# A change to a kernel

A Trainium2 kernel in raw Bass. Each change is traced through the code before it is run; then its result is given, and at the end why.

## The inputs

From the reference program:

~~~python
kernel_name = 'mk_gnn_ffn_d4_gnn_r8_38f386'
~~~

The reference program's inputs, by name, type and shape:

~~~text
x: float32 [6250, 256]
src: int32 [100000]
dst: int32 [100000]
edge_weight: float32 [100000]
L0_ffn_gate_w: float32 [256, 8]
L0_ffn_gate_b: float32 [8]
L0_ffn_w1: float32 [8, 256, 1024]
L0_ffn_b1: float32 [8, 1024]
L0_ffn_w2: float32 [8, 1024, 256]
L0_ffn_b2: float32 [8, 256]
L1_gnn_W: float32 [256, 256]
L1_gnn_a_left: float32 [8, 32]
L1_gnn_a_right: float32 [8, 32]
L1_ffn_weight: float32 [256, 256]
L1_ffn_bias: float32 [256]
L2_gnn_W: float32 [256, 256]
L2_gnn_b: float32 [256]
L2_gnn_bn_w: float32 [256]
L2_gnn_bn_b: float32 [256]
L2_ffn_gate_w: float32 [256, 8]
L2_ffn_gate_b: float32 [8]
L2_ffn_W1: float32 [8, 256, 512]
L2_ffn_b1: float32 [8, 512]
L2_ffn_W2: float32 [8, 512, 256]
L2_ffn_b2: float32 [8, 256]
L3_gnn_W_gcn: float32 [256, 64]
L3_gnn_b_gcn: float32 [64]
L3_gnn_g0: float32 [64]
L3_gnn_beta0: float32 [64]
L3_gnn_W1: float32 [64, 256]
L3_gnn_a_src1: float32 [4, 64]
L3_gnn_a_dst1: float32 [4, 64]
L3_gnn_b1: float32 [256]
L3_gnn_g1: float32 [256]
L3_gnn_beta1: float32 [256]
L3_gnn_W2: float32 [256, 256]
L3_gnn_a_src2: float32 [4, 64]
L3_gnn_a_dst2: float32 [4, 64]
L3_gnn_b2: float32 [256]
L3_gnn_g2: float32 [256]
L3_gnn_beta2: float32 [256]
L3_ffn_Wg: float32 [256, 8]
L3_ffn_bg: float32 [8]
L3_ffn_W1: float32 [8, 256, 512]
L3_ffn_b1: float32 [8, 512]
L3_ffn_W2: float32 [8, 512, 256]
L3_ffn_b2: float32 [8, 256]
~~~

## The kernel

This version passes the check below. Parts that the changes do not touch are left out, as marked.

~~~python
import numpy as np
import concourse.bass as bass
from concourse import mybir
from contextlib import ExitStack
F32 = mybir.dt.float32
BF16 = mybir.dt.bfloat16
I32 = mybir.dt.int32
ALU = mybir.AluOpType
ACT = mybir.ActivationFunctionType
AX = mybir.AxisListType
DVE, PE, ACTE, SPE = mybir.EngineType.DVE, mybir.EngineType.PE, mybir.EngineType.Activation, mybir.EngineType.SP
P = 128
N_NODES, D, N_EDGES = 6250, 256, 100000
# ... lines 14 to 17 left out
J = 14
CH = P * J
NC = -(-N_EDGES // CH)
# ... lines 21 to 25 left out
HELP_EVERY, HELP_SLOT = 4, 1
HELP_FIRST = HELP_EVERY + HELP_SLOT
HELPED = range(HELP_FIRST, NC - 1, HELP_EVERY)
HELP_LOAD = 16
# ... lines 30 to 41 left out
    def sb(self, name, shape, dt=F32):
        return self.stack.enter_context(self.nc.sbuf_tensor(f"{self.name}_{name}", shape, dt))
    def ps(self, name, shape, dt=F32):
        return self.stack.enter_context(self.nc.psum_tensor(f"{self.name}_{name}", shape, dt))
    def sem(self, name):
        self.sems.append(self.nc.alloc_semaphore(f"{self.name}_{name}"))
        return self.sems[-1]
class Chain:
    def __init__(self, eng, sem, base=0):
        self.eng, self.sem, self.base, self.n = eng, sem, base, 0
    def do(self, ins, wait=True):
        ins.then_inc(self.sem, 1)
        self.n += 1
        if wait:
            self.eng.wait_ge(self.sem, self.base + self.n)
# ... lines 57 to 63 left out
    return bass.AP(tensor=ap.tensor, offset=offset, ap=[list(d) for d in dims])
def registers(nc, engine, values, most, waited):
    if waited:
        _, loaded = nc.values_load_multi_w_load_instructions(values, engines=(engine,), min_val=0, max_val=most)
    else:
        _, loaded = nc.values_load_multi_w_load_instructions(values, engines=(engine,), min_val=0, max_val=most,
                                                             skip_runtime_bounds_check_because="the program has made them itself, in this range")
    return loaded
# ... lines 72 to 92 left out
class EdgeTables:
    BLOCKS = NC // 2
    def __init__(self, nc, g, ph, spare):
# ... lines 96 to 120 left out
        (self.blank, self.d_in, self.s_in, self.help_in, self.no_src, self.rs_done, self.ops, self.rs_t, self.rs_ready, self.hot, self.hot_used,
         self.hist_done, self.hist_ready, self.off_done, self.below_done, self.kept, self.numbers, self.listed, self.looked_up, self.low_ready, self.next_done,
         self.stored, self.tri_ready, self.firsts, self.first_done, self.cast) = (
            ph.sem(n) for n in ("edges_blank", "d_in", "s_in", "help_in", "no_src", "rs_done", "ops", "rs_t", "rs_ready", "hot", "hot_used",
                                "hist_done", "hist_ready", "off_done", "below_done", "kept", "numbers", "listed", "looked_up", "low_ready", "next_done",
                                "edges_stored", "tri_ready", "firsts", "first_done", "cast"))
    def load(self, sp):
        g, around = self.g, self.around
        dst, src, full = g.dst_dram, g.src_dram, NC - 1
        e0 = full * CH
        sp.wait_ge(self.blank, 2)
        sp.dma_start(around[:, 1:full, :], dram_view(dst, CH - 1, [[J, P], [CH, full - 1], [1, J + 2]])).then_inc(self.d_in, 16)
        sp.dma_start(around[1:P, 0, :], dram_view(dst, J - 1, [[J, P - 1], [1, J + 2]])).then_inc(self.d_in, 16)
        sp.dma_start(around[0:1, 0, 1:J + 2], dram_view(dst, 0, [[J, 1], [1, J + 1]])).then_inc(self.d_in, 16)
        sp.dma_start(around[0:LP, full, :], dram_view(dst, e0 - 1, [[J, LP], [1, J + 2]])).then_inc(self.d_in, 16)
        sp.dma_start(around[LP:LP + 1, full, 0:LR + 1], dram_view(dst, e0 + LP * J - 1, [[J, 1], [1, LR + 1]])).then_inc(self.d_in, 16)
        sp.wait_ge(self.no_src, 1)
        sp.dma_start(g.src_idx[:, 0:full * J].rearrange("p (c j) -> p c j", j=J),
                     dram_view(src, 0, [[J, P], [CH, full], [1, J]])).then_inc(self.s_in, 16)
        sp.dma_start(g.src_idx[0:LP, full * J:NC * J], dram_view(src, e0, [[J, LP], [1, J]])).then_inc(self.s_in, 16)
        sp.dma_start(g.src_idx[LP:LP + 1, full * J:full * J + LR], dram_view(src, e0 + LP * J, [[J, 1], [1, LR]])).then_inc(self.s_in, 16)
        sp.dma_start(dram_view(g.help_dram, 0, [[P, len(HELPED)], [1, P], [1, 1]]), dram_view(src, HELP_FIRST * CH + J - 1, [[HELP_EVERY * CH, len(HELPED)], [J, P], [1, 1]]), allow_slow_non_contiguous=True).then_inc(self.help_in, 16)
        sp.wait_ge(self.cast, 1)
        sp.dma_start(g.dst_blocks.rearrange("(p c) j -> p (c j)", p=P), self.dstf[:, :]).then_inc(self.kept, 16)
    def store(self, sp):
# ... lines 146 to 148 left out
        sp.wait_ge(self.help_in, 16)
# ... lines 150 to 305 left out
    def turn(self, pe):
        pe.wait_ge(self.hist_ready, 2)
        self.nc.tensor.transpose(self.p_below, self.below[:, :], self.g.ident[0:NT, 0:NT]).then_inc(self.below_done, 1)
# ... lines 309 to 321 left out
    sb = lambda n, s, d=F32: nc.keep.enter_context(nc.sbuf_tensor(n, s, d))
# ... lines 323 to 341 left out
    g.help_dram = dr("help_dram", [1, len(HELPED) * P], I32)
    g.filled = nc.alloc_semaphore("filled")
    return g
R = 4
# ... lines 346 to 373 left out
class GroupNorms:
    def __init__(self, nc, g, ph, tag="g"):
# ... lines 376 to 380 left out
        self.first, self.second = Chain(dv, self.varied), Chain(dv, self.fitted)
# ... lines 382 to 403 left out
    def wait_fit(self, eng, n):
        eng.wait_ge(self.fitted, 2 * (n + 1))
# ... lines 406 to 416 left out
class Products:
# ... lines 418 to 425 left out
    def scalar(self, ac):
# ... lines 427 to 429 left out
        def normalise(i, s):
# ... lines 431 to 433 left out
            else:
                f = self.g.agg[:, bass.ds(i, 1), 0:self.kb * kp].rearrange("p a d -> p (a d)")
# ... lines 436 to 441 left out
    def tensor(self, pe, rhs):
# ... lines 443 to 445 left out
        def turn(i, s):
            pe.wait_ge(self.normal, i + 3)
            pe.wait_ge(self.copied, i + 1)
            if kp < P:
                pe.nop(nofuse=True)
            for b in range(kb):
                last = nc.tensor.transpose(self.p_x[s][0:kp, b, :], self.xn[:, s, b * kp:(b + 1) * kp], self.g.ident[:, :])
            last.then_inc(self.turned, 1)
# ... lines 454 to 459 left out
        ahead(pe, NT, turn, multiply)
def ahead_of_all(n, first, second):
    first(0, 0)
    for i in range(n):
        if i + 1 < n:
            first(i + 1, (i + 1) % 2)
        second(i, i % 2)
LAG = 4
class FedProducts(Products):
# ... lines 469 to 471 left out
    def scalar(self, ac, before=None, behind=None):
# ... lines 473 to 493 left out
    def tensor(self, pe, rhs):
        nc = self.nc
        def turn(i, s):
            pe.wait_ge(self.normal, i + 1)
            if i >= 2:
                pe.wait_ge(self.copied, i - 1)
            for b in range(2):
                last = nc.tensor.transpose(self.p_x[s][:, b, :], self.xn[:, s, b * P:(b + 1) * P], self.g.ident[:, :])
            last.then_inc(self.turned, 1)
# ... lines 503 to 509 left out
        ahead_of_all(NT, turn, multiply)
class Combining:
    NB = 3
    def __init__(self, nc, g, ph, weights):
# ... lines 514 to 517 left out
        self.used = ph.sem("used")
        self.got = [ph.sem(f"got{s}") for s in range(self.NB)]
    def load(self, sp, n):
        if n >= self.NB:
            sp.wait_ge(self.used, self.K * GROUP * (n - self.NB + 1))
        for k in range(self.K):
            at = k * NP + n * GROUP * P
            sp.dma_start(self.row[:, n % self.NB, k, :, :], self.g.back[at:at + GROUP * P, :].rearrange("(t p) d -> p t d", p=P)).then_inc(self.got[n % self.NB], 16)
    def add(self, dv, n, u, k):
        V, i = self.nc.vector, n * GROUP + u
        if u == 0 and k == 0:
            dv.wait_ge(self.got[n % self.NB], 16 * self.K * (n // self.NB + 1))
        if k:
            dv.wait_ge(self.used, self.K * i + k)
        x, row = self.g.x[:, i, :], self.row[:, n % self.NB, k, u, :]
        if self.weights[k] is None:
            V.tensor_tensor(x, x, row, ALU.add).then_inc(self.used, 1)
        else:
            V.scalar_tensor_tensor(out=x, in0=row, scalar=self.weights[k][:, i:i + 1], in1=x, op0=ALU.mult, op1=ALU.add).then_inc(self.used, 1)
    def take_stats(self, dv, n, u):
        dv.wait_ge(self.used, self.K * (n * GROUP + u + 1))
# ... lines 539 to 563 left out
def gat_table(nc, g, name, w, a_left, a_right, heads, din, out_in, table, inject, from_x, weights=None):
    H, C, KB = heads, D // heads, -(-din // P)
    kp = min(din, P)
    cols = D + 3 * H
    with Phase(nc, name) as ph:
# ... lines 569 to 590 left out
        def in_groups(eng, body):
# ... lines 592 to 597 left out
            with eng.Fori(1, NG // 2) as i:
# ... lines 599 to 602 left out
        with nc.Block() as block:
            @block.sync
            def _(sp):
# ... lines 606 to 609 left out
                if fed:
                    for n in range(3):
                        feed.load(sp, n)
                def store(n, s):
                    if fed and n + 3 < NG:
                        feed.load(sp, n + 3)
                    sp.wait_ge(prod.taken, GROUP * n + GROUP + ahead_by)
                    sp.dma_start(table[bass.ds(n * GROUP * P, GROUP * P), :].rearrange("(t p) d -> p t d", p=P), row[:, s, :, 0:D + H]).then_inc(stored[s], 16)
# ... lines 618 to 625 left out
            def _(gp):
                nc.gpsimd.iota(who[:, :, :], [[P, 2], [-C, H]], base=0, channel_multiplier=1).then_inc(seq, 1)
                def scatter(n, s):
                    if not (isinstance(n, int) and n < 2):
                        gp.wait_ge(scattered[s], 16 * GROUP * ((n - s) // 2))
                    nc.gpsimd.tensor_copy(idx[:, s, :], g.first_edge[:, bass.ds(n * GROUP, GROUP)]).then_inc(idx_ready, 1)
# ... lines 632 to 641 left out
            def _(dv):
# ... lines 643 to 668 left out
                def room(n, s):
                    if not (isinstance(n, int) and n < 2):
# ... lines 671 to 706 left out
ATT = ("sides", "left", "forward", "carry_old", "carry", "blocked", "old", "merged", "backward", "carry_back", "blocked_back", "maximum",
# ... lines 708 to 710 left out
assert 16 % R == 0
def gather_pass(nc, g, name, table, width, heads=0, inject=None, begun=False):
    H = heads
# ... lines 714 to 716 left out
    n_att = len(ATT)
    step = {n: k + 1 for k, n in enumerate(ATT)}
    with Phase(nc, name) as ph:
        rows = ph.sb("rows", [P, R, J, W])
        hot = ph.sb("hot", [P, J, P])
        more_hot, more_near = ph.sb("more_hot", [P, 2, P]), ph.sb("more_near", [P, J])
        win = ph.sb("win", [P, W])
        moved = ph.sb("moved", [P, 2, 2 * P])
        base = ph.sb("base", [P, NT + 1])
        base_i = ph.sb("base_i", [P, NT + 1], I32)
        bank = lambda n: ph.ps(n, [P, 512])
        p_win = bank("p_win")
        p_out = [bank(f"p_out{k}") for k in range(2)]
        seq, setup_v, squared, halves, used, copied, placed, shifted, added = (
            ph.sem(n) for n in ("seq", "setup_v", "squared", "halves", "used", "copied", "placed", "shifted", "added"))
        more_near_ready, more_parts, more_used, more_copied, more_shifted, more_added = (
            ph.sem(n) for n in ("more_near_ready", "more_parts", "more_used", "more_copied", "more_shifted", "more_added"))
# ... lines 734 to 741 stand in the diff
            B = R if H == 4 else R // 2
            inj = ph.sb("inj", [P, 2, B, J, Q])
            reset = ph.sb("reset", [Q, 2, B, 2, P])
            a, b, m = ph.sb("a", [P, Q, J]), ph.sb("b", [P, H, J]), ph.sb("m", [P, H, J])
            fifth, z_top = ph.sb("fifth", [P, 3 * HJ + H]), ph.sb("z_top", [P, HJ + H])
            e = fifth[:, 0:2 * HJ + H]
            old = ph.sb("old", [1, H])
            carry = ph.sb("carry", [Q, R, P + 1])
            back = ph.sb("back", [H, P + 1])
            resets_f, resets_b = ph.sb("resets_f", [P, Q, J]), ph.sb("resets_b", [P, H, J])
            fold, minus = ph.sb("fold", [1, H]), ph.sb("minus", [1, H])
            p_turn, p_f, p_w, p_v, p_z = (bank(n) for n in ("p_turn", "p_f", "p_w", "p_v", "p_z"))
            p_1, p_3, p_2, p_4 = p_turn[0:Q, 0:P], p_turn[0:H, P:2 * P], p_turn[:, 2 * P:2 * P + Q], p_turn[:, 2 * P + Q:2 * P + Q + H]
            flat_v, flat_a = p_v[:, 0:Q * J], p_v[:, Q * J:2 * Q * J]
            v, most = (t.rearrange("p (q j) -> p q j", q=Q) for t in (flat_v, flat_a))
            z = p_z[:, 0:3 * HJ + H]
            weight = p_w[:, 0:HJ].rearrange("p (j h) -> p j h", h=H)
            att, weighed, turned, exped, factor, scaled, spread = (
                ph.sem(n) for n in ("att", "weighed", "turned", "exped", "factor", "scaled", "spread"))
            side = [ph.sem(f"side{s}") for s in range(2)]
        def turns(eng, body):
            for c in range(R):
                body(c, c)
            length = 2 * R if H else R
            with eng.Fori(0, (NC - 2 * R) // length) as i:
                for k in range(R, R + length):
                    body(length * i + k, k)
            for c in range(NC - R, NC):
                body(c, c)
        slot = lambda k: k // B % 2
        assert NC % (2 * R) == 0 and J % 2 == 0
        first_of = lambda c: isinstance(c, int) and c == 0
        last_of = lambda c: isinstance(c, int) and c == NC - 1
        def info(engine, c, k, n):
            return registers(nc, engine, g.chunk_info[0:1, bass.ds(c, 1), k:k + n].rearrange("p a k -> p (a k)"), NT - 1 if engine == DVE else P, waited=False)
# ... lines 777 to 789 stand in the diff
                def load(b, s):
                    chunks = bass.ds(b * B, B)
                    sp.dma_start(inj[:, s, :, :, :].rearrange("p c j q -> p (c j q)"),
# ... lines 793 to 825 stand in the diff
                for c in range(NC):
                    s = c % R
                    if c >= R:
                        gp.wait_ge(used, 2 * (c - R) + 4)
                    for j in range(J - 1 if c in helped else J):
                        at = c * J + j
                        gp.indirect_dma_start(rows[:, s, j, 0:width + H], None, table, bass.IndirectOffsetOnAxis(g.src_idx[:, at:at + 1], 0)).then_inc(got[s], 16)
            @block.vector
            def _(dv):
                V = nc.vector
                once = Chain(dv, setup_v)
                dv.wait_ge(seq, 1)
                once.do(V.tensor_copy(base[:, :], base_i[:, :]))
                once.do(V.memset(g.agg_wide[:, NT if begun else 0:, 0:W], 0.0))
                V.sem_inc(added, 2)
                V.sem_inc(more_added, 1)
                if H:
                    V.sem_inc(scaled, 2)
                    once.do(V.memset(p_z[:, :], 0.0))
                    once.do(V.memset(carry[:, R - 1, P:P + 1], -BIG))
# ... lines 846 to 848 left out
                def attention(c, k):
                    s = k % R
# ... lines 851 to 855 left out
                    edges = bass.ds(c * J, J)
# ... lines 857 to 859 left out
                    def start():
                        dv.wait_ge(side[slot(k)], 32 * (c // (2 * B) + 1) if isinstance(c, int) else 16 // B * (c - k) + 32 * (k // (2 * B) + 1))
                        do("sides", V.tensor_copy(v, inj[:, slot(k), k % B, :, :].rearrange("p j q -> p q j")))
# ... lines 863 to 866 left out
                        do("carry_old", V.tensor_copy(carry[:, s, 0:1], carry[:, (s - 1) % R, P:P + 1]))
# ... lines 868 to 897 left out
                def weighted(c, s, half):
                    dv.wait_ge(exped, 3 * c + 3)
                    js = slice(half * HALF, (half + 1) * HALF)
                    x = rows[:, s, js, 0:width].rearrange("p j (h c) -> p j h c", h=H)
                    V.tensor_tensor(x, x, weight[:, js, :].unsqueeze(3).to_broadcast([P, HALF, H, C]), ALU.mult).then_inc(weighed, 1)
                def add(c, tile):
                    dv.wait_ge(shifted, c + 1)
                    for k in range(2):
                        into = g.agg_wide[:, bass.ds(tile + k, 1), 0:W].rearrange("p a w -> p (a w)")
                        V.tensor_tensor(into, into, p_out[k][:, 0:W], ALU.add).then_inc(added, 1)
                    dv.wait_ge(added, 2 * c + 4)
                def keep(c, tile):
                    dv.wait_ge(factor, c + 1)
                    kept = g.agg[:, bass.ds(tile, 1), 0:D].rearrange("p a (h c) -> p (a h) c", h=H)
                    V.tensor_tensor(kept, kept, p_f[:, 0:H].unsqueeze(2).to_broadcast([P, H, C]), ALU.mult).then_inc(scaled, 1)
                    kept = g.agg[:, bass.ds(tile, 1), D:D + Q].rearrange("p a (b h) -> p (a b) h", h=H)
                    V.tensor_tensor(kept, kept, p_f[:, 0:H].unsqueeze(1).to_broadcast([P, 2, H]), ALU.mult).then_inc(scaled, 1)
                    dv.wait_ge(scaled, 2 * c + 4)
                def further(c, tile, more):
                    dv.nop(nofuse=True)
                    with dv.If(0 < more):
                        before = earlier(DVE, c)
                        with dv.Fori(0, more) as r:
                            k = nc.s_assert_within(tile + 1 + r, 1, NT - 1, skip_runtime_bounds_check_because="the loop ends at the chunk's last tile")
                            q = before + r
                            V.tensor_scalar(more_near[:, :], g.near[:, bass.ds(c * J, J)], base[:, bass.ds(r + 1, 1)], None, ALU.subtract).then_inc(more_near_ready, 1)
# ... lines 924 to 931 left out
                            for u in range(2):
                                into = g.agg_wide[:, bass.ds(k + u, 1), 0:W].rearrange("p a w -> p (a w)")
# ... lines 934 to 936 left out
                def turn(c, k):
                    s = k % R
                    dv.nop(nofuse=True)
                    tile_before, tile, more = info(DVE, c, 0, 3)
                    ahead_of = H and not last_of(c)
                    if ahead_of:
                        start, carried, backward, carried_back, exponents = attention(c + 1, k + 1)
                        start()
                    if H:
                        weighted(c, s, 0)
                    if ahead_of:
                        carried()
                    if not first_of(c):
                        add(c - 1, tile_before)
                    if H:
                        keep(c, tile)
                    if ahead_of:
                        backward()
                    if H:
                        weighted(c, s, 1)
                    further(c, tile, more)
                    dv.nop(nofuse=True)
                    if ahead_of:
                        carried_back()
                        exponents()
# ... lines 962 to 964 left out
                turns(dv, turn)
# ... lines 966 to 969 left out
            def _(ac):
                def hots(c, half):
                    ac.wait_ge(used, 2 * c + half + 1)
                    for j in range(half * HALF, (half + 1) * HALF):
                        last = nc.scalar.activation(hot[:, j, :], g.iota[:, :], ACT.Square, scale=-1.0, bias=g.near[:, bass.ds(c * J + j, 1)])
                    last.then_inc(squared, 1)
                    ac.wait_ge(squared, 2 * c + half + 1)
                    ones = hot[:, half * HALF:(half + 1) * HALF, :].rearrange("p j n -> p (j n)")
                    nc.scalar.activation(ones, ones, ACT.Relu, scale=-1.0, bias=g.ones[:, 0:1]).then_inc(halves, 1)
                def place(c, s):
                    if not (isinstance(c, int) and c < 2):
# ... lines 981 to 983 left out
                    nc.scalar.activation(moved[:, s % 2, :], g.slide[:, bass.ds(at, 2 * P)], ACT.Identity).then_inc(placed, 1)
                def resets(c):
                    if not first_of(c):
                        ac.wait_ge(att, (c - 1) * n_att + step["backward"])
                    for out, q, t in ((resets_f, Q, g.fwd_reset), (resets_b, H, g.bwd_reset)):
                        nc.scalar.activation(out[:, :, :], t[:, bass.ds(c * J, J)].unsqueeze(1).to_broadcast([P, q, J]), ACT.Identity).then_inc(spread, 1)
# ... lines 990 to 997 left out
                def copy_win(c):
                    ac.wait_ge(used, 2 * c + 4)
# ... lines 1000 to 1002 left out
                def turn(c, k):
                    s = k % R
                    hots(c, 1)
                    if not last_of(c):
                        if H and not (isinstance(c, int) and c == NC - 2):
                            resets(c + 2)
                        place(c + 1, s + 1)
                        hots(c + 1, 0)
                        if H:
                            exps(c + 1, (s + 1) % R)
                    copy_win(c)
# ... lines 1014 to 1020 left out
                turns(ac, turn)
            @block.tensor
            def _(pe):
                nc.tensor.sem_inc(used, 2)
# ... lines 1025 to 1039 left out
                def further(c, s, more):
                    pe.nop(nofuse=True)
                    with pe.If(0 < more):
# ... lines 1043 to 1048 left out
                        with pe.Fori(0, more) as r:
# ... lines 1050 to 1060 left out
                def sums(c, s, j0, j1):
                    for j in range(j0, j1):
# ... lines 1063 to 1067 left out
                        if j % HALF == HALF - 1:
                            last.then_inc(used, 1)
                def turn(c, k):
                    s = k % R
                    nxt = (s + 1) % R
                    pe.nop(nofuse=True)
                    more, = info(PE, c, 2, 1)
                    pe.wait_ge(placed, c + 1)
                    t = (lambda k: turn_of(c + 1, nxt, k)) if H and not last_of(c) else (lambda k: None)
                    if H:
                        pe.wait_ge(exped, 3 * c + 1)
                        pe.wait_ge(scaled, 2 * c + 2)
                        nc.tensor.matmul(p_f[:, 0:H], g.ones[0:1, :], g.ones[0:1, 0:H], start=True, stop=False)
                        nc.tensor.matmul(p_f[:, 0:H], moved[0:1, s % 2, 0:P], minus[0:1, :], start=False, stop=False)
                        nc.tensor.matmul(p_f[:, 0:H], moved[0:1, s % 2, 0:P], fold[0:1, :], start=False, stop=True).then_inc(factor, 1)
                    else:
                        landed(pe, c, s)
                    t(0)
                    if not first_of(c):
                        shift_before(c, s)
                    t(1)
                    further(c, s, more)
                    pe.nop(nofuse=True)
                    if not first_of(c):
                        pe.wait_ge(copied, c)
                    sums(c, s, 0, SPLIT)
                    t(2)
                    sums(c, s, SPLIT, HALF)
                    t(3)
                    sums(c, s, HALF, J)
# ... lines 1098 to 1100 left out
                turns(pe, turn)
                shift_before(NC, NC)
def c_uses(c, s, n):
    return n * (c // R + 1) if isinstance(c, int) else n // R * (c - s) + n
def linear_layer(nc, g, name, table, heads, eps, w, bias, rows):
    H, C, NG = heads, D // heads, NT // GROUP
    with Phase(nc, name) as ph:
# ... lines 1108 to 1111 left out
        first, second = GroupNorms(nc, g, ph, "a"), GroupNorms(nc, g, ph, "b")
        prod = FedProducts(nc, g, ph, D, first)
# ... lines 1114 to 1120 left out
        with nc.Block() as block:
            @block.sync
            def _(sp):
                def load(n):
                    sp.dma_start(own[:, n % 2, :, :], table[n * GROUP * P:(n + 1) * GROUP * P, 0:D].rearrange("(t p) d -> p t d", p=P)).then_inc(loaded[n % 2], 16)
# ... lines 1126 to 1158 left out
            def _(dv):
# ... lines 1160 to 1203 left out
                for n in range(-1, NG + 1):
                    for u in range(GROUP):
                        if n + 1 < NG:
# ... lines 1207 to 1212 left out
                            if u >= 3:
                                for k in ((0, 1), (2, 3), (4, 5), (6,))[u - 3]:
                                    first.tile((n + 1) * GROUP + k)
# ... lines 1216 to 1295 left out
class TableWeights:
    def __init__(self, nc, g, ph, w, a_left, a_right, heads, KB, kp):
        self.nc, self.g, self.w, self.sides, self.H, self.KB, self.kp = nc, g, w, (a_left, a_right), heads, KB, kp
        H = heads
# ... lines 1300 to 1309 left out
    def load(self, sp):
        sp.dma_start(self.w_in[0:self.kp, 0:self.KB, :], self.w.rearrange("(b p) n -> p b n", p=self.kp)).then_inc(self.w_loaded, 16)
        for side, a in enumerate(self.sides):
            for ob in range(2):
                sp.dma_start(self.acol[:, side, ob:ob + 1], dram_view(a, ob * P, [[1, P], [1, 1]])).then_inc(self.w_loaded, 16)
# ... lines 1315 to 1334 left out
        V, H, kp = self.nc.vector, self.H, self.kp
# ... lines 1336 to 1350 left out
        V, H, kp = self.nc.vector, self.H, self.kp
# ... lines 1352 to 1354 left out
def turned_norm(nc, g, name, kind, bias, gamma, beta, elu=False, heads=0, own_table=None, w=None, table_of=None, table=None, inject=None):
    BN_EPS, NB = 1e-5, 3
# ... lines 1357 to 1359 left out
    H = heads
# ... lines 1361 to 1370 left out
    with Phase(nc, name) as ph:
# ... lines 1372 to 1381 left out
        if gat:
# ... lines 1383 to 1385 left out
            seq, prod, fixed = (ph.sem(n) for n in ("seq", "prod", "fixed"))
            loaded = [ph.sem(f"loaded{s}") for s in range(NB)]
            heads_of = lambda t: t.rearrange("p a (h c) -> p a h c", h=H)
        if gcn:
            summed, fixed = ph.sem("summed"), ph.sem("fixed")
# ... lines 1391 to 1415 left out
        with nc.Block() as block:
# ... lines 1417 to 1466 left out
            def _(pe):
                mm = nc.tensor.matmul
                def turn(q):
                    if not lin:
                        pe.wait_ge(fixed, q + 1)
                    if gat:
                        pe.wait_ge(prod, q + 1)
                    if q >= 2:
                        pe.wait_ge(copied if lin else evicted, q - 1)
                    for t in tiles(q):
                        u = t - q * QT
                        for b in range(FB):
                            to, tile, part = p_t[q % 2][b][0:kp, u * P:(u + 1) * P], g.agg[:, t, b * kp:(b + 1) * kp], slice(b * kp, (b + 1) * kp)
                            if gat:
                                mm(to, tile, g.ident[:, :], start=True, stop=False)
                                last = mm(to, own[:, q % NB, u, part], g.ident[:, :], start=False, stop=True)
                            else:
                                last = nc.tensor.transpose(to, tile, g.ident[:, :])
                    last.then_inc(turned, 1)
# ... lines 1486 to 1533 left out
            def _(ac):
# ... lines 1535 to 1548 left out
                A.activation(std[0:kp, :], var[0:kp, :], ACT.Sqrt, scale=1.0 / N_NODES, bias=eps[0:kp, 0:1]).then_inc(rooted, 1)
# ... lines 1550 to 1564 left out
            def _(dv):
# ... lines 1566 to 1583 left out
                for q in range(NQ):
                    if gat:
                        V.tensor_tensor(heads_of(sums(q)), heads_of(sums(q)), inv[:, span(q), :].unsqueeze(3).to_broadcast([P, len(tiles(q)), H, C]), ALU.mult).then_inc(fixed, 1)
                    if gcn:
# ... lines 1588 to 1590 left out
                        V.tensor_tensor(h, h, g.dinv[:, span(q)].unsqueeze(2).to_broadcast([P, len(tiles(q)), kp]), ALU.mult).then_inc(fixed, 1)
# ... lines 1592 to 1715 left out
    sb = lambda n, s, d=F32: nc.keep.enter_context(nc.sbuf_tensor(n, s, d))
# ... lines 1717 to 1741 left out
def pipeline(eng, n, stages, unroll=2, peeled=0, before=None):
# ... lines 1743 to 1761 left out
def front(nc, g, name, w, bias, top2, softmax, prefetch, room_known=None):
    K, NG = 1 + top2, NT // GROUP
    NB = 5 if top2 else NG
    with Phase(nc, name) as ph:
# ... lines 1766 to 1775 left out
        first, second, later, eq, tmp, place, over = (group(n) for n in ("first", "second", "later", "eq", "tmp", "place", "over"))
# ... lines 1777 to 1781 left out
        ids_i, ids = ph.sb("ids_i", [P, NT], I32), ph.sb("ids", [P, NT])
# ... lines 1783 to 1805 left out
        with nc.Block() as block:
# ... lines 1807 to 1838 left out
            def _(ac):
# ... lines 1840 to 1844 left out
                def name_rows(n):
                    if n == 0:
                        ac.wait_ge(ops, 1)
                    nc.scalar.activation(row[:, n % NB, :, D:D + 1].rearrange("p t a -> p (t a)"), ids[:, tiles_of(n)], ACT.Identity).then_inc(named, 1)
# ... lines 1849 to 1875 left out
            def _(pe):
                mm = nc.tensor.matmul
                def turn(t):
                    n, u = divmod(t, GROUP)
                    pe.wait_ge(normal, t + 1)
                    if t >= 2:
                        pe.wait_ge(copied, t - 1)
                    for k in range(2):
                        last = nc.tensor.transpose(p_x[t % 2][:, k, :], row[:, n % NB, u, k * P:(k + 1) * P], g.ident[:, :])
                    last.then_inc(turned, 1)
# ... lines 1886 to 1990 left out
def front_by_tile(nc, g, name, w, bias, softmax, prefetch):
    K, NG, NR, NV = 2, NT // GROUP, 8, 2
    with Phase(nc, name) as ph:
# ... lines 1994 to 2002 left out
        first, second, later, eq, em = (group(n) for n in ("first", "second", "later", "eq", "em"))
# ... lines 2004 to 2031 left out
        with nc.Block() as block:
# ... lines 2033 to 2085 left out
            def _(pe):
                mm = nc.tensor.matmul
                def turn(t):
                    pe.wait_ge(normal, t + 1)
                    if t >= 2:
                        pe.wait_ge(copied, t - 1)
                    for k in range(2):
                        last = nc.tensor.transpose(p_x[t % 2][:, k, :], row[:, t % NR, k * P:(k + 1) * P], g.ident[:, :])
                    last.then_inc(turned, 1)
# ... lines 2095 to 2228 left out
def clear_first(eng, g, zero, sem):
    n = 0
    for e in range(E):
        eng.dma_start(dram_view(g.expert_rows, e * REGION * RW, [[ROOM // P * RW, P], [1, ROOM // P * RW]]), zero[:, 0:ROOM // P * RW]).then_inc(sem, 16)
        n += 1
    part = BACK // P * D // 7
    for q in range(7):
        eng.dma_start(dram_view(g.back, q * part, [[BACK // P * D, P], [1, part]]), zero[:, 0:part]).then_inc(sem, 16)
        n += 1
    return n
class RoomWeights:
    def __init__(self, nc, own, w1, b1, w2, b2):
        sb = lambda n, s: own.enter_context(nc.sbuf_tensor(f"e0_{n}", s, F32))
# ... lines 2242 to 2248 left out
    def load(self, eng, e, s):
        one = bass.ds(e, 1)
        eng.dma_start(self.w1s[:, s, :, :], self.w1[one, :, :].rearrange("e (k p) f -> p (e k) f", p=P)).then_inc(self.w_in[s], 16)
        eng.dma_start(self.w2s[:, s, :, :], self.w2[one, :, :].rearrange("e (b p) d -> p (e b) d", p=P)).then_inc(self.w_in[s], 16)
        eng.dma_start(self.b2s[:, s, :], self.b2[one, :].to_broadcast([P, D])).then_inc(self.w_in[s], 16)
    def first_two(self, eng, placed):
        eng.dma_start(self.b1r[:, :], self.b1.rearrange("e (b p) -> (e b) p", p=P)).then_inc(self.b_in, 16)
# ... lines 2256 to 2258 left out
class TileWeights:
    def __init__(self, nc, g, own, w1, b1, w2, b2):
        name = f"e2_{nc.next_id()}"
        sb = lambda n, s: own.enter_context(nc.sbuf_tensor(f"{name}_{n}", s, F32))
# ... lines 2263 to 2270 left out
    def load(self, eng, placed):
        F = self.F
        eng.dma_start(self.b1r[:, :], self.b1.rearrange("e (b p) -> (e b) p", p=P)).then_inc(self.b_in, 16)
        for e in range(E):
            if e > 0:
                placed(min(e, NT // GROUP - 1))
            one = slice(e, e + 1)
            eng.dma_start(self.w1s[:, e, :].rearrange("p (k f) -> p k f", k=2), self.w1[one, :, :].rearrange("e (k p) f -> p (e k) f", p=P)).then_inc(self.w_in, 16)
            eng.dma_start(self.w2s[:, e, :].rearrange("p (b d) -> p b d", b=self.HB), self.w2[one, :, :].rearrange("e (b p) d -> p (e b) d", p=P)).then_inc(self.w_in, 16)
def experts_by_room(nc, g, name, wt):
# ... lines 2281 to 2285 left out
    with Phase(nc, name) as ph:
# ... lines 2287 to 2313 left out
        with nc.Block() as block:
            @block.sync
            def _(sp):
                def rows(e):
                    sp.dma_start(xin[:, :, :], g.expert_rows[bass.ds(e * REGION, ROOM), :].rearrange("(t p) d -> p t d", p=P)).then_inc(x_in, 16)
# ... lines 2319 to 2336 left out
            def _(pe):
# ... lines 2338 to 2340 left out
                def turn(e, t):
                    if t == 0:
                        pe.wait_ge(x_in, 16 * (e + 1))
                    if not (starting(e) and t < 2):
                        pe.wait_ge(copied, RT * e + t - 1)
                    for k in range(2):
                        last = nc.tensor.transpose(p_x[t % 2][:, k, :], xin[:, t, k * P:(k + 1) * P], g.ident[:, :])
                    last.then_inc(turned, 1)
# ... lines 2349 to 2385 left out
            def _(gp):
# ... lines 2387 to 2390 left out
                def number(e, s):
# ... lines 2392 to 2396 left out
                    G.tensor_tensor(place[:, :], own[:, s, :, 0], g.pen[:, bass.ds(e * RT, RT)], ALU.add).then_inc(summed, 1)
# ... lines 2398 to 2420 left out
            def _(ac):
# ... lines 2422 to 2434 left out
                def expert(e, s):
                    if not starting(e):
                        ac.wait_ge(down, RT * e)
                    for b in range(HB):
                        for h, cols in enumerate(HALVES):
# ... lines 2440 to 2442 left out
                            nc.scalar.activation(ht[:, b, cols], p_h[u % 2][:, 0:cols.stop - cols.start], ACT.Relu, bias=b1t[:, bass.ds(e * HB + b, 1)]).then_inc(hidden, 1)
# ... lines 2444 to 2453 left out
            def _(dv):
# ... lines 2455 to 2466 left out
                def clean(e, t):
# ... lines 2468 to 2472 left out
                    for k in range(3):
# ... lines 2474 to 2478 left out
                        fixed = V.copy_predicated(r, bad[:, :], fill[:, k, :])
                        if k < 2:
                            step.do(fixed)
                        else:
                            fixed.then_inc(made, 1)
# ... lines 2484 to 2503 left out
def experts_by_tile(nc, g, name, wt):
    F, HB = wt.F, wt.HB
    w1s, w2s, w_in = wt.w1s, wt.w2s, wt.w_in
    with Phase(nc, name) as ph:
# ... lines 2508 to 2523 left out
        def experts(eng, engine):
            loaded = []
            def before(t, steps):
                eng.nop(nofuse=True)
                loaded[:] = registers(nc, engine, g.tile_expert[0:1, bass.ds(t + AHEAD, steps + 2)], E - 1, waited=False)
            return before, lambda place: bass.ds(loaded[place], 1)
        with nc.Block() as block:
# ... lines 2531 to 2552 left out
            def _(pe):
# ... lines 2554 to 2558 left out
                def turn(i, s, at):
                    pe.wait_ge(x_in[s], uses(i, s))
                    pe.wait_ge(copied, i + 1)
                    for k in range(2):
                        last = nc.tensor.transpose(p_x[s % 2][:, k, :], xin[:, s, k * P:(k + 1) * P], g.ident[:, :])
                    last.then_inc(turned, 1)
                def first(i, s, at):
# ... lines 2566 to 2614 left out
def combine(nc, g, name, weights, measured=False, out=None):
    K, NG, NB = len(weights), NT // GROUP, 3
    with Phase(nc, name) as ph:
        row = ph.sb("row", [P, NB, K, GROUP, D])
        norms = Norms(nc, g, ph) if measured else None
        used, stored = ph.sem("used"), ph.sem("stored")
        got = [ph.sem(f"got{s}") for s in range(NB)]
        plain = weights[0] is None
        per = K * (1 if plain else GROUP)
        with nc.Block() as block:
            @block.sync
            def _(sp):
                for n in range(NG):
                    if n >= NB:
                        sp.wait_ge(used, per * (n - NB + 1))
                    for k in range(K):
                        at = k * NP + n * GROUP * P
                        sp.dma_start(row[:, n % NB, k, :, :], g.back[at:at + GROUP * P, :].rearrange("(t p) d -> p t d", p=P)).then_inc(got[n % NB], 16)
            @block.scalar
            def _(ac):
                if measured:
                    norms.scalar(ac)
                if out is not None:
                    for n in range(NG):
                        ac.wait_ge(used, per * (n + 1))
                        at, full = n * GROUP * P, GROUP if n < NG - 1 else GROUP - 1
                        ac.dma_start(out[at:at + full * P, :].rearrange("(t p) d -> p t d", p=P), g.x[:, n * GROUP:n * GROUP + full, :]).then_inc(stored, 16)
                    ac.dma_start(out[(NT - 1) * P:N_NODES, :], g.x[0:LAST, NT - 1, :]).then_inc(stored, 16)
                    ac.wait_ge(stored, 16 * (NG + 1))
            @block.vector
            def _(dv):
                V = nc.vector
                done = 0
                for n in range(NG):
                    dv.wait_ge(got[n % NB], 16 * K * (n // NB + 1))
                    for k in range(K):
                        if plain:
                            x = g.x[:, n * GROUP:(n + 1) * GROUP, :]
                            if k > 0:
                                dv.wait_ge(used, done)
                            V.tensor_tensor(x, x, row[:, n % NB, k, :, :], ALU.add).then_inc(used, 1)
                            done += 1
                        else:
                            for u in range(GROUP):
                                i = n * GROUP + u
                                x = g.x[:, i, :]
                                if k > 0:
                                    dv.wait_ge(used, done - GROUP + 1)
                                V.scalar_tensor_tensor(out=x, in0=row[:, n % NB, k, u, :], scalar=weights[k][:, i:i + 1], in1=x, op0=ALU.mult, op1=ALU.add).then_inc(used, 1)
                                done += 1
                    if measured:
                        dv.wait_ge(used, done)
# ... lines 2667 to 2670 left out
                dv.wait_ge(used, done)
def setup4(nc, g):
    sb = lambda n, s, d=F32: nc.keep.enter_context(nc.sbuf_tensor(n, s, d))
# ... lines 2674 to 2704 left out
LG = 7
# ... lines 2706 to 2714 left out
def rotations(nc, g):
    with Phase(nc, "rot") as ph:
# ... lines 2717 to 2720 left out
        srcf, inside, late, half, sin, tmp, tmp2, keyed = (wide(k) for k in range(8))
# ... lines 2722 to 2727 left out
        ids, got = ph.sb("ids", [P, LG], I32), ph.sb("got", [P, LG, 4])
# ... lines 2729 to 2749 left out
        before, after = ph.sb("before", [P, P]), ph.sb("after", [P, P])
        own, around = ph.sb("own", [P, VAR]), ph.sb("around", [P, UB, 2 * VAR])
        sel, coefs = ph.sb("sel", [P, 3, P]), ph.sb("coefs", [P, 3, P])
        last, none = ph.sb("last", [P, 3]), ph.sb("none", [P, 3])
# ... lines 2754 to 2788 left out
        with nc.Block() as block:
            @block.sync
            def _(sp):
# ... lines 2792 to 2798 left out
                with sp.Fori(0, n) as q:
                    sp.wait_ge(e_read_done, q + 1)
                    for dram, tile in ((g.dst_dram, e_dst_i), (g.src_dram, e_src_i), (g.w_dram, e_w)):
                        sp.dma_start(tile[0:PB, :], dram[bass.ds(q * EB, EB)].rearrange("(p t) -> p t", t=TB)).then_inc(e_in_dma, 16)
                sp.wait_ge(sized, 2)
                total = sp.value_load(sizes[0:1, 3:4], min_val=0, max_val=N_EDGES)
                sp.dma_start(g.steps[bass.ds(total, UB), :], inert[:, :]).then_inc(padded, 16)
                sp.dma_start(g.x[:, 0:NT - 1, :], g.x_dram[0:(NT - 1) * P, :].rearrange("(t p) d -> p t d", p=P)).then_inc(x_in, 16)
                sp.dma_start(g.x[0:LAST, NT - 1, :], g.x_dram[(NT - 1) * P:N_NODES, :]).then_inc(x_in, 16)
# ... lines 2808 to 2829 left out
            def _(gp):
# ... lines 2831 to 2860 left out
                with gp.Fori(0, n) as i:
                    G.tensor_copy(ids[:, :], edge[:, bass.ds(i * LG, LG)]).then_inc(ids_ready, 1)
                    gp.wait_ge(ids_ready, i + 1)
                    gp.nop(nofuse=True)
                    for k in range(LG):
                        gp.indirect_dma_start(got[:, k, :], None, g.late_records, bass.IndirectOffsetOnAxis(ids[:, k:k + 1], 0)).then_inc(fetched, 16)
                    gp.wait_ge(fetched, 16 * LG * (i + 1))
                    gp.nop(nofuse=True)
                    G.tensor_copy(all_got[:, bass.ds(i * LG, LG), :], got[:, :, :]).then_inc(moved_on, 1)
# ... lines 2870 to 2875 left out
            def _(dv):
# ... lines 2877 to 3009 left out
                z.do(V.tensor_scalar(rec[:, 0:TP, 0], half, -2.0, None, ALU.mult), wait=False)
# ... lines 3011 to 3126 left out
            def _(ac):
# ... lines 3128 to 3138 left out
                A.activation(half, w[:, :], ACT.Sin, scale=0.5).then_inc(l_sq, 1)
                ac.wait_ge(l_sq, 1)
                A.activation(half, half, ACT.Square).then_inc(l_waves, 1)
# ... lines 3142 to 3235 left out
        sb = lambda n, s, d=F32: own.enter_context(nc.sbuf_tensor(n, s, d))
# ... lines 3237 to 3270 left out
~~~

## The check

Each version is built for the chip and then run in the instruction-level simulator with its race detector on. The run must end, and the outputs must be finite and agree with the reference within bounds. A version can fail by a data race, a semaphore race, a deadlock, NaN or inf, wrong values, a read of memory that it has not written, or a refusal by the build. The simulator fills memory that was never written with NaN and refuses most reads of bytes that still belong to an earlier tile.

## Change 1, to the kernel above

~~~diff
--- before.py
+++ after.py
@@ -734,8 +734,9 @@
         got = [ph.sem(f"got{s}") for s in range(R)]
         helped = HELPED if not H else range(0)
         if helped:
-            help_in, handed = ph.sem("help_in"), ph.sem("handed")
-            help_idx = ph.sb("help_idx", [1, len(HELPED), P], I32)
+            handed = ph.sem("handed")
+            help_in = [ph.sem(f"help_in{b}") for b in range(2)]
+            help_idx = ph.sb("help_idx", [1, 2, P], I32)
             stage = ph.sb("stage", [P, 2, width + H])
             staged = [ph.sem(f"staged{b}") for b in range(2)]
         if H:
@@ -777,13 +778,11 @@
         def earlier(engine, c):
             return registers(nc, engine, g.further_from[0:1, bass.ds(c, 1)], NT - 1, waited=True)[0]
         def landed(eng, c, s):
-            fixed = isinstance(c, int)
-            if not helped or s != HELP_SLOT or fixed and c < helped.start:
+            if not helped or s != HELP_SLOT or isinstance(c, int) and c < HELP_FIRST:
                 eng.wait_ge(got[s], c_uses(c, s, 16 * J))
             else:
-                first = helped.start - HELP_EVERY - s
-                eng.wait_ge(got[s], 16 * J + 16 * first // R + 16 * (J - 1) // R * (c - s))
-                eng.wait_ge(handed, 16 // R * (c - s) - 16 * first // R)
+                eng.wait_ge(got[s], 16 * J + 16 * (J - 1) // R * (c - s))
+                eng.wait_ge(handed, 16 // R * (c - s))
         with nc.Block() as block:
             @block.sync
             def _(sp):
@@ -793,33 +792,54 @@
                                  inject.rearrange("(p e) q -> p (e q)", p=P)[:, bass.ds(b * (B * J * Q), B * J * Q)]).then_inc(side[s], 16)
                     sp.dma_start(reset[:, s, :, :, :].rearrange("q c a p -> q (c a p)"),
                                  g.resets_dram[chunks, :, :].rearrange("(o c) a p -> o (c a p)", o=1).to_broadcast([Q, B * 2 * P])).then_inc(side[s], 16)
-                if H:
-                    for s in range(2):
-                        load(s, s)
-                    with sp.Fori(0, NC // (2 * B) - 1) as i:
-                        for s in range(2):
-                            sp.wait_ge(used, 2 * (2 * B * i + B * s + B - 1) + 4)
-                            load(2 * i + 2 + s, s)
-                def fetch(q, b):
-                    for r in range(0, P, HELP_LOAD):
-                        ids = registers(nc, SPE, help_idx[0:1, bass.ds(q, 1), r:r + HELP_LOAD].rearrange("p a k -> p (a k)"), N_NODES - 1, waited=False)
+                def names(q, b):
+                    sp.dma_start(help_idx[:, b, :], g.help_dram[:, bass.ds(q * P, P)]).then_inc(help_in[b], 16)
+                def fetch(b, half):
+                    for r in range(half * (P // 2), (half + 1) * (P // 2), HELP_LOAD):
+                        ids = registers(nc, SPE, help_idx[0:1, b, r:r + HELP_LOAD], N_NODES - 1, waited=False)
                         for k in range(HELP_LOAD):
                             sp.dma_start(stage[r + k:r + k + 1, b, :], table[bass.ds(ids[k], 1), 0:width + H]).then_inc(staged[b], 16)
                 def hand(q, b):
                     sp.wait_ge(staged[b], 16 * P * ((q - b) // 2 + 1))
-                    sp.wait_ge(used, 2 * (HELP_EVERY * q + helped.start - R) + 4)
+                    sp.wait_ge(used, 2 * (R * q + HELP_FIRST - R) + 4)
                     sp.dma_start(rows[:, HELP_SLOT, J - 1, 0:width + H], stage[:, b, :]).then_inc(handed, 16)
+                def sides(b, s):
+                    sp.wait_ge(used, 2 * (B * b + B - 1) + 4)
+                    load(b + 2, s)
+                def turn(q, b, last=False):
+                    first = isinstance(q, int) and q == 0
+                    sp.wait_ge(help_in[b], 16 * ((q - b) // 2 + 1))
+                    sp.nop(nofuse=True)
+                    if not last:
+                        names(q + 1, 1 - b)
+                    fetch(b, 0)
+                    if H == 8:
+                        sides(0, 0) if first else sides(2 * q - 1, 1)
+                    elif H and not first:
+                        sides(q - 1, 1 - b)
+                    fetch(b, 1)
+                    if H == 8 and not first:
+                        sides(2 * q, 0)
+                    hand(q, b)
                 if helped:
-                    sp.dma_start(help_idx[:, :, :].rearrange("o q p -> o (q p)"), g.help_dram).then_inc(help_in, 16)
-                    sp.wait_ge(help_in, 16)
-                    sp.nop(nofuse=True)
-                    with sp.Fori(0, len(helped) // 2) as i:
-                        for b in range(2):
-                            fetch(2 * i + b, b)
-                            hand(2 * i + b, b)
-                    if len(helped) % 2:
-                        fetch(len(helped) - 1, 0)
-                        hand(len(helped) - 1, 0)
+                    names(0, 0)
+                if H:
+                    for s in range(2):
+                        load(s, s)
+                if helped:
+                    turn(0, 0)
+                    with sp.Fori(0, (len(helped) - 2) // 2) as i:
+                        turn(2 * i + 1, 1)
+                        turn(2 * i + 2, 0)
+                    for q in range(len(helped) - 2 + len(helped) % 2, len(helped)):
+                        turn(q, q % 2, q == len(helped) - 1)
+                    if H:
+                        for b in range((len(helped) - 1) * R // B + (H == 8), NC // B - 2):
+                            sides(b, b % 2)
+                elif H:
+                    with sp.Fori(0, NC // (2 * B) - 1) as i:
+                        for s in range(2):
+                            sides(2 * i + s, s)
             @block.gpsimd
             def _(gp):
                 nc.gpsimd.iota(base_i[:, :], [[P, NT + 1]], base=0, channel_multiplier=0).then_inc(seq, 1)
~~~

### Trace

**Step 1. The hunks.**
1. Declarations, reached only when `helped` is non-empty. `help_in` becomes two semaphores, and `help_idx` shrinks from [1, 13, P] to [1, 2, P]. `handed`, `stage` and `staged` stay.
2. `landed`: the term `first` disappears from the `got` and `handed` thresholds.
3. The SP program: `names`, a half-wise `fetch(b, half)`, `hand`, `sides` and `turn` replace the old loops. The peeling becomes `turn(0, 0)`, then a `Fori`, then a Python tail.

**Step 2. The constants.** CH = 128 * 14 = 1792. NC = ceil(100000 / 1792) = 56. `HELPED = range(HELP_FIRST, NC - 1, HELP_EVERY)` = range(5, 55, 4) = 5, 9, 13, ..., 49, 53, which has 13 members. R = 4. The line `helped = HELPED if not H else range(0)` is unchanged, so a pass with heads has an empty `helped` and a pass without heads has 13 helped chunks. The `H == 8` branches inside `turn` are therefore never taken.

**Step 3. The path with heads.** Does it still load the same blocks? `names(0, 0)` is skipped, `load(0,0)` and `load(1,1)` run, then `elif H` runs `Fori(0, NC // (2 * B) - 1)` with `sides(2 * i + s, s)`. With b = 2i + s the wait is 2 * (B(2i+s) + B - 1) + 4, equal to the old 2 * (2Bi + Bs + B - 1) + 4, and the load is of b + 2 = 2i + 2 + s. For B = 4 there are 6 trips and the last load is block 13 = 56/4 - 1. For B = 2 there are 13 trips and the last is block 27. Identical to before. This also shows that the end of `Fori` is exclusive; `turns` agrees, since 12 trips of 4 from chunk 4 reach chunk 51 and the Python tail begins at 52.

**Step 4. `landed`.** The removed `first` was 5 - 4 - 1 = 0, so the thresholds do not move. At c = 5, s = 1: `got` 224 + 52 * 4 = 432 = 224 + 13 * 16, and `handed` 4 * 4 = 16. At c = 49: `handed` 4 * 48 = 192, or 12 hands. At c = 53: 208, or 13 hands. Chunk 1 takes the ordinary branch. Harmless, and these numbers state how many hands the consumers require.

**Step 5. The two-slot `help_idx`.** Can `names(q + 1, 1 - b)` overwrite ids of turn q - 1 still needed? Turn q - 1 ends in `hand`, which waits for `staged` to reach the full count of 128 row loads. Each of those loads carried a register taken from that slot, so the slot has been read before turn q issues the new names. The line `sp.wait_ge(staged[b], 16 * P * ((q - b) // 2 + 1))` closes it. As to reading before arrival: `turn` waits on `help_in[b]` at 16 * ((q - b) // 2 + 1) ahead of `fetch`. Only one names DMA is in flight per semaphore, so a full 16 means landed, as the Trainium skill's DMA page on the increment of 16 requires.

**Step 6. `stage` reuse.** Turn q writes stage[b] after `hand(q - 2)` read it by DMA. Is that read complete? `hand(q - 1)` waited for `used` at 2 * (4(q-1) + 1) + 4. With the opening increment of 2 and two per chunk, that is the end of chunk 4q - 3, exactly the chunk fed by `hand(q - 2)`. PE sums that chunk only after `landed` saw `handed`. The same chain covers the `rows` slot, whose previous user is chunk 4q + 1 for hand q. The order holds.

**Step 7. Operands and shapes.** `help_idx[:, b, :]` is [1, 128], and `g.help_dram[:, bass.ds(q * P, P)]` is [1, 128] int32 inside a [1, 1664] tensor. `help_idx[0:1, b, r:r + 16]` yields 16 ids, with r covering 0..48 and then 64..112, so both halves make 128. SBUF use falls, and there is one semaphore more. Nothing here looks refusable.

**Step 8. Which turns run.** Is every q from 0 to 12 taken once?
- `turn(0, 0)`: q = 0.
- `sp.Fori(0, (len(helped) - 2) // 2)` = Fori(0, 11 // 2 = 5). Trip 0 does q = 1, 2; trip 2 does q = 5, 6; trip 4 does q = 9, 10.
- The tail is `range(len(helped) - 2 + len(helped) % 2, len(helped))` = range(13 - 2 + 1, 13) = range(12, 13), so only q = 12, b = 0, with last = True.

q = 11 is absent. After an odd length the leftover turns are 11 and 12, but the parity term raises the start to 12. The count of 13 was checked in Step 2 against the listed range; the old code, with 13 // 2 = 6 trips for q = 0..11 and one odd tail, fits it.

**Step 9. The consequence on SP.** Names DMAs on `help_in[0]`: `names(0, 0)`, then those issued by turns 1, 3, 5, 7, 9 for q = 2, 4, 6, 8, 10. That makes six, so the semaphore ends at 96. `names(11, 1)` comes from turn 10. `names(12, 0)` could come only from turn 11, which does not exist. Turn 12 begins with `sp.wait_ge(help_in[0], 16 * (12 // 2 + 1))` = 112. The value is 96 and nothing printed raises it again, since SP itself is the only issuer and is stopped at that wait.

**Step 10. The consequence elsewhere.** `handed` has received hands 0..10 = 176. PE at chunk 49 (slot 1) calls `landed`, which requires 192. It stops, `used` stops rising, and GpSimd then stops on its `used` waits for later chunks. The skipped turn would block the consumers even if SP did not stand still. Neither side can release the other.

**Step 11. Whether something comes earlier.** Turns 0 to 10 are ordered by Steps 5 and 6. The new `help_in` semaphores are allocated in the phase and start where the passing semaphores do; the phase's clearing lines are left out. The call sites of `gather_pass` are left out as well, but the help table is built and `help_dram` filled for precisely the headless pass, whose default is `heads=0`. No race or unwritten read was found before chunk 49.

**Step 12. Weighing.** The missing q = 11 is fixed by integer arithmetic on every schedule. It leaves SP waiting for 112 on a semaphore that reaches 96, and PE waiting for 192 on one that reaches 176. The forecast is that the headless gather pass will never finish: a deadlock.

Verdict before the run: it deadlocks (chance of passing: 3 in 100).

### Result

The version deadlocked.

~~~text
DeadlockException: Deadlock detected!
simulate(): machine quiescent with 5 timeline(s) still parked — deadlock:
  The program has branches, so an instruction said to be still to come may never run.
  Core 0: SP is stuck at I-23285 (EventSemaphore, just before kernel.py:69): g2p_20494_help_in0 (Sem120) is 96 and must be >= 112. Everything found on this core that adds to it has run; SP I-21430 (DMACopy, kernel.py:796) is the last in program order.
  Core 0: ACT is stuck at I-28483 (EventSemaphore, just before kernel.py:69): g2p_20494_shifted (Sem107) is 48 and must be >= 49. PE I-29394 (Matmult, kernel.py:1054) adds 1 on each pass of its loop, and PE is stuck in that loop at I-29518; 8 more instructions would add to it.
  Core 0: PE is stuck at I-29518 (EventSemaphore, just before kernel.py:1054): g2p_20494_handed (Sem119) is 176 and must be >= 192. SP I-24192 (DMACopy, kernel.py:805) would add 16, but comes 266 instructions after I-23285, where SP is stuck.
  Core 0: DVE is stuck at I-73540 (FusedRegOps, just before kernel.py:927): g2p_20494_shifted (Sem107) is 48 and must be >= 49. PE I-29394 (Matmult, kernel.py:1054) adds 1 on each pass of its loop, and PE is stuck in that loop at I-29518; 8 more instructions would add to it.
  Core 0: PL is stuck at I-26437 (RegisterMove, just before kernel.py:852): g2p_20494_used (Sem104) is 100 and must be >= 102. PE I-29486 (Matmult, kernel.py:1087) adds 1 on each pass of its loop, and PE is stuck in that loop at I-29518; 15 more instructions would add to it.
~~~

## Trying a fix

Step 8 finds the fault: the tail range omits turn 11. Steps 9 and 10 predict SP at `help_in0` 96 against 112 and PE at `handed` 176 against 192. The tail must start at 11, where the loop ends, hence subtract the parity.

~~~diff
--- before.py
+++ after.py
@@ -832,5 +832,5 @@
                         turn(2 * i + 1, 1)
                         turn(2 * i + 2, 0)
-                    for q in range(len(helped) - 2 + len(helped) % 2, len(helped)):
+                    for q in range(len(helped) - 1 - len(helped) % 2, len(helped)):
                         turn(q, q % 2, q == len(helped) - 1)
                     if H:
~~~

Five loop trips cover turns 1 to 10 and the tail now covers 11 and 12. Turn 11 issues `names(12, 0)`, raising `help_in[0]` to 112, and its hand raises `handed` to 192; turn 12 brings 208. An even length of 12 would start the tail at 11, also right. The remaining risk is a fault after chunk 49 that the deadlock hid, but both turns repeat the ordering of those that ran. Chance of passing: 93 in 100.

The patched version passed the check.

The run confirms the cause: the check passes, and turns 11 and 12 and the chunks from 49 on bring no second fault in the simulator; the patched version was not run on a chip. The patch cures the fault. It adds no wait and gives up nothing of the change: the two-slot `help_idx`, the halves of `fetch` and the dynamic loop stay. The start is also right for an even length of four or more.

## Why change 1 failed

A wait for at least a count can end only if the program issues enough increments, and each turn consumes its own names and, unless it is the last, issues those of the next, so each index must run exactly once. The code's arithmetic decides the case. Before the change, 13 // 2 = 6 trips took q = 0 to 11 and the odd tail took 12. A chip would hang as well (not run): the Trainium skill's page on debugging hangs lists unsatisfiable semaphore waits as a cause.

The trace in hindsight. The forecast was right. Step 8 decided it by listing the trips and the tail, and Steps 9 and 10 reached the counts at which SP and PE stand. Step 11 rests on left-out lines for the phase's semaphore clearing and the call sites. The patched version's pass agrees with Steps 5 to 7: the simulator reports no race in the reuse of the slots and of `stage`, and the build accepts the new operands.

To carry over. When a loop is peeled into a first turn, an unrolled-by-two dynamic loop and a tail, list every index with the real count and check that the tail starts where the loop ends, here at 1 + 2 * trips. A skipped turn also loses whatever it prefetches for the next one.
